# A change to a kernel

A Trainium2 kernel in raw Bass. Each change is traced through the code before it is run; then its result is given, and at the end why.

## The inputs

From the reference program:

~~~python
kernel_name = 'mk_recurrent_d1_jaxref_r8_b64d6f'
~~~

The reference program's inputs, by name, type and shape:

~~~text
L0_attn_hidden_states: float32 [4, 512, 256]
L0_attn_W_qkv: float32 [256, 8192]
L0_attn_W_z: float32 [256, 4096]
L0_attn_W_b: float32 [256, 32]
L0_attn_W_a: float32 [256, 32]
L0_attn_conv_w: float32 [8192, 4]
L0_attn_dt_bias: float32 [32]
L0_attn_A_log: float32 [32]
L0_attn_norm_w: float32 [128]
L0_attn_W_out: float32 [4096, 256]
L0_ffn_W_router: float32 [8, 256]
L0_ffn_W_sgate: float32 [1, 256]
L0_ffn_Ws_gate_up: float32 [256, 1408]
L0_ffn_Ws_down: float32 [704, 256]
L0_ffn_We_gate_up: float32 [8, 256, 352]
L0_ffn_We_down: float32 [8, 176, 256]
~~~

## The kernel

This version passes the check below. Parts that the changes do not touch are left out, as marked.

~~~python
from contextlib import ExitStack
import numpy as np
import concourse.bass as bass
from concourse import mybir
F32 = mybir.dt.float32
BF16 = mybir.dt.bfloat16
ALU = mybir.AluOpType
ACT = mybir.ActivationFunctionType
AX = mybir.AxisListType
P = 128
BASE = 1
BATCH, T, D = 4, 512, 256
KT = D // P
NV, NK, KC = 32, 16, 4
REP = NV // NK
C = 128
NC_ = T // C
TILES = BATCH * NC_
U = REP * NC_
STEPS = NK * BATCH
UNITS = STEPS * U
E, I_MOE, I_SH = 8, 176, 704
F = E * I_MOE + I_SH
FT = -(-F // P)
NSMALL = 2 * NV + E + 1
LN_EPS, L2_EPS, RMS_EPS = 1e-5, 1e-6, 1e-6
LOG_DECAY_MIN = -110.0
ROUND = 1.5 * 2.0 ** 23
MASKED = -30000.0
LEVELS = (2, 4, 8, 16, 32, 64)
NL = len(LEVELS)
BETA, GAM, NGAM, WSUF, GAMC = range(5)
KINDS = 5
def constants():
    r, c = np.arange(P)[:, None], np.arange(P)[None, :]
    def merge(s):
        return ((r // s) % 2 == 0) & (c // s == r // s + 1)
    parts = [r == c, r <= c, r > c, np.ones((P, P), bool), (c < r) * MASKED, merge(1) * -1.0]
    parts += [merge(s) for s in LEVELS]
    parts += [np.broadcast_to(np.arange(E) - E, (P, E))]
    return np.ascontiguousarray(np.concatenate([np.asarray(x, np.float32) for x in parts], 1))
IDENT, UPTO, AFTER, ONES, HIDE, MERGE1, MERGE2 = (P * k for k in range(7))
IOTA = MERGE2 + NL * P
NCONST = IOTA + E
def prepare_block(nc, x, small_w, decay_rows, keep, g_rows, comb_rows):
    cst, xnT, prep = keep["cst"], keep["xnT"], keep["prep"]
    with ExitStack() as ctx:
        def sb(name, shape, dt=F32):
            return ctx.enter_context(nc.sbuf_tensor(name, shape, dt))
        def sem(name):
            return ctx.enter_context(nc.semaphore(name))
# ... lines 52 to 85 left out
        ps_t = [ctx.enter_context(nc.psum_tensor(f"ps_t{k}", [P, 512], F32)) for k in range(2)]
        ps_s = [ctx.enter_context(nc.psum_tensor(f"ps_s{k}", [P, 512], F32)) for k in range(2)]
        ps_g = [ctx.enter_context(nc.psum_tensor(f"ps_g{k}", [P, 512], F32)) for k in range(4)]
# ... lines 89 to 118 left out
            def link(ins):
                chain[0] += 1
                ins.then_inc(vec, 1)
                dve.wait_ge(vec, chain[0])
# ... lines 123 to 179 left out
            def pick(hot, src):
                link(nc.vector.tensor_reduce(top[:, :], src[:, :, :], AX.X, ALU.max))
                topb = top[:, :].unsqueeze(2).to_broadcast([P, TILES, E])
                link(nc.vector.tensor_tensor(hit[:, :, :], src[:, :, :], topb, ALU.is_equal))
                link(nc.vector.tensor_tensor(hit[:, :, :], hit[:, :, :], iota, ALU.mult))
                link(nc.vector.tensor_reduce(top[:, :], hit[:, :, :], AX.X, ALU.min))
                link(nc.vector.tensor_tensor(hot[:, :, :], iota, topb, ALU.is_equal))
# ... lines 187 to 198 left out
        def _(pool):
            pool.wait_ge(var_ready, 1)
            nc.gpsimd.tensor_tensor(rstd[:, :], var[:, :], expo[:, :], ALU.pow).then_inc(pow_done, 1)
# ... lines 202 to 214 left out
            def units(ap):
                return ap.rearrange("p (s u) -> p s u", u=U)
# ... lines 217 to 274 left out
def ffn_block(nc, wg_dram, wu_dram, wd_dram, keep, comb_rows):
# ... lines 276 to 284 left out
    GROUPS = ((0, 1), (1, 4), (4, 9), (9, FT))
    comb_v = comb_rows.rearrange("(t e) c -> t e c", e=E + 1)
    with ExitStack() as ctx:
        def sb(name, shape, dt=F32):
            return ctx.enter_context(nc.sbuf_tensor(name, shape, dt))
        def sem(name):
            return ctx.enter_context(nc.semaphore(name))
# ... lines 292 to 297 left out
        ps_g = [ctx.enter_context(nc.psum_tensor(f"fps_g{k}", [P, 512], F32)) for k in range(2)]
        ps_u = [ctx.enter_context(nc.psum_tensor(f"fps_u{k}", [P, 512], F32)) for k in range(2)]
        ps_o = [ctx.enter_context(nc.psum_tensor(f"fps_o{k}", [P, 512], F32)) for k in range(2)]
        w_in, wd_in, scale_in = [sem(f"ffn_w_in{k}") for k in range(len(GROUPS))], sem("wd_in"), sem("scale_in")
        g_ps, u_ps, silu_done, prod_done, hid_done = sem("g_ps"), sem("u_ps"), sem("silu_done"), sem("prod_done"), sem("hid_done")
        o_ps, gate_done = sem("o_ps"), sem("gate_done")
        block = ctx.enter_context(nc.Block())
        @block.sync
        def _(sp):
            for k, (j0, j1) in enumerate(GROUPS):
                cols = slice(j0 * P, j1 * P)
                sp.dma_start(wg[:, :, cols], wg_dram[:, :, cols]).then_inc(w_in[k], 16)
                sp.dma_start(wu[:, :, cols], wu_dram[:, :, cols]).then_inc(w_in[k], 16)
            sp.dma_start(wd[:, :, :], wd_dram).then_inc(wd_in, 16)
        @block.gpsimd
        def _(pool):
            with pool.Fori(0, BATCH) as b:
                pool.wait_ge(hid_done, b * FT + BASE)
                for j, p0, p1, e in spans:
                    src = comb_v[bass.ds(b * NC_, NC_), e, :].unsqueeze(0).to_broadcast([p1 - p0, NC_, P])
                    nc.gpsimd.dma_start(scale[p0:p1, j, :].rearrange("p (c t) -> p c t", c=NC_), src).then_inc(scale_in, 16)
        @block.scalar
        def _(act):
            act.sem_inc(silu_done, BASE)
            act.sem_inc(gate_done, BASE)
            with act.Fori(0, BATCH) as b:
                for j in range(FT):
                    act.wait_ge(g_ps, b * FT + j + 1)
                    act.wait_ge(hid_done, b * FT + max(j - 1, 0) + BASE)
                    nc.scalar.activation(silu_g[:, j % 2, :], ps_g[j % 2][:, :], ACT.Silu).then_inc(silu_done, 1)
                for c in range(NC_):
                    act.wait_ge(o_ps, b * NC_ + c + 1 + BASE)
                    nc.scalar.activation(gate[:, bass.ds(b * NC_ + c, 1), :], ps_o[c % 2][:, 0:D],
                                         ACT.Silu).then_inc(gate_done, 1)
# ... lines 332 to 371 left out
def recurrent_block(nc, x, w_in_dram, w_z_dram, w_out_dram, norm_dram, keep, g_rows, out):
    cst, xnT, prep, gate = keep["cst"], keep["xnT"], keep["prep"], keep["gate"]
    with ExitStack() as ctx:
        def sb(name, shape, dt=F32):
            return ctx.enter_context(nc.sbuf_tensor(name, shape, dt))
        def sem(name):
            return ctx.enter_context(nc.semaphore(name))
# ... lines 379 to 397 left out
        conv = sb("conv", [P, 4, T])
# ... lines 399 to 407 left out
        kw = [sb(f"kw{k}", [P, U, P]) for k in range(2)]
        scores = [sb(f"scores{k}", [P, U, C]) for k in range(2)]
# ... lines 410 to 412 left out
        inv = [sb(f"inv{k}", [P, U, C]) for k in range(2)]
        invT = sb("invT", [P, U, C])
        wneg = sb("wneg", [P, U, C])
        state = sb("state", [P, REP * P])
        resid = sb("resid", [P, REP * P])
        from_state = sb("from_state", [P, REP * P])
        upd = sb("upd", [P, REP * P])
# ... lines 420 to 427 left out
        ps = [ctx.enter_context(nc.psum_tensor(f"rps{k}", [P, 512], F32)) for k in range(8)]
        PROJ_BANK = (4, 5, 6, 7)
        ORDER = (1, 2, 3, 0)
        rows_in, cols_in, win_in, wz_in, wout_in, norm_in = (sem(s) for s in ("rows_in", "cols_in", "win_in", "wz_in", "wout_in", "norm_in"))
        init, passed = sem("init"), sem("passed")
        dt_ps, proj_ps, q_ps, k_ps, v_ps, kk_ps, w_ps, x_ps = (
            sem(s) for s in ("dt_ps", "proj_ps", "q_ps", "k_ps", "v_ps", "kk_ps", "w_ps", "x_ps"))
        z_ps, ks_ps, qs_ps, u_ps, o_ps, gT_ps, out_ps = (
            sem(s) for s in ("z_ps", "ks_ps", "qs_ps", "u_ps", "o_ps", "gT_ps", "out_ps"))
        decay_done, conv0_done, mixed_done, ksq_done, qsq_done, v_done, w_done = (
            sem(s) for s in ("decay_done", "conv0_done", "mixed_done", "ksq_done", "qsq_done", "v_done", "w_done"))
        z_done, fs_done, upd_done, osq_done, gT_done, wout_done = (
            sem(s) for s in ("z_done", "fs_done", "upd_done", "osq_done", "gT_done", "wout_done"))
        tap_done, bm1_done, b_done, m_done, kw_done, inv1_done, inv_done = (
            sem(s) for s in ("tap_done", "bm1_done", "b_done", "m_done", "kw_done", "inv1_done", "inv_done"))
        r_done, st_done, o_done, gated_done, acc_done = (sem(s) for s in ("r_done", "st_done", "o_done", "gated_done", "acc_done"))
# ... lines 444 to 446 left out
        WX = 2 * NL
        INV = 4 * NL - 2
        BS = 2 * (NL - 1)
        x_back = [t[:, :, :].rearrange("p a n -> p (a n)")[:, 0:NC_ * D] for t in (decay, bm1, conv, mixed)]
        block = ctx.enter_context(nc.Block())
        def counts(i, b):
            return lambda k: i * (k * BATCH) + k * b + BASE
        @block.sync
        def _(sp):
# ... lines 456 to 459 left out
            with sp.Fori(0, NK) as i:
# ... lines 461 to 466 left out
                for b in range(BATCH):
# ... lines 468 to 476 left out
                    sp.sem_inc(passed, 1)
                    sp.wait_ge(st_done, st_used)
                    sp.sem_inc(passed, 1)
                    sp.wait_ge(fs_done, fs_used)
                    sp.sem_inc(passed, 1)
                    sp.dma_start(cols[b % 2][:, :], prep[:, bass.ds(step, 1), :]).then_inc(cols_in, 16)
                    if b == 0:
                        z_used, out_used = sp.snap(i * (2 * BATCH) + 2 + BASE), sp.snap(i + 1)
                        sp.wait_ge(z_ps, z_used)
                        sp.sem_inc(passed, 1)
                        sp.dma_start(w_z[:, :, :], w_z_dram[bass.ds(i, 1)].rearrange("o p k n -> (o p) k n")).then_inc(wz_in, 16)
# ... lines 488 to 499 left out
        def _(pe):
            ident = cst[:, IDENT:IDENT + P]
            def scan_parts(r, n):
                def read_state(c):
                    pe.wait_ge(st_done, n(5) + (2 * c - 1))
                    pe.wait_ge(upd_done, n(4) + c)
                    pe.wait_ge(o_done, n(4) + c)
                    cs = slice(c * C, (c + 1) * C)
                    nc.tensor.matmul(ps[6][:, 0:REP * P], qkT[r][:, 1, cs], state[:, :], start=True, stop=True).then_inc(ks_ps, 1)
                    nc.tensor.matmul(ps[7][:, 0:REP * P], qkT[r][:, 0, cs], state[:, :], start=True, stop=True).then_inc(qs_ps, 1)
                def solve(c):
                    if c:
                        pe.wait_ge(r_done, n(6) + 2 * c)
                    for g in range(REP):
                        rhs = resid[:, g * P:(g + 1) * P] if c else v[r][:, g * NC_, :]
                        last = nc.tensor.matmul(ps[6][:, g * P:(g + 1) * P], inv[r][:, g * NC_ + c, :], rhs,
                                                start=True, stop=True)
                    last.then_inc(u_ps, 1)
                def attend(c):
                    pe.wait_ge(upd_done, n(4) + c + 1)
                    if c:
                        pe.wait_ge(fs_done, n(6) + 2 * c)
                    for g in range(REP):
                        last = nc.tensor.matmul(ps[7][:, g * P:(g + 1) * P], scores[r][:, g * NC_ + c, :],
                                                upd[:, g * P:(g + 1) * P], start=True, stop=True)
                    if c < NC_ - 1:
                        for g in range(REP):
                            last = nc.tensor.matmul(ps[7][:, (REP + g) * P:(REP + g + 1) * P], kw[r][:, g * NC_ + c, :],
                                                    upd[:, g * P:(g + 1) * P], start=True, stop=True)
                    last.then_inc(o_ps, 1)
                return read_state, solve, attend
            def gated_transpose(n, g):
                pe.wait_ge(gated_done, n(8) + 8)
                pe.wait_ge(inv_done, n(INV) + INV)
                for c in range(NC_):
                    last = nc.tensor.transpose(ps[2 + g][:, c * C:(c + 1) * C], gated[:, c, g * P:(g + 1) * P], ident)
                last.then_inc(gT_ps, 1)
            def project_out(n, c, loads):
                if c == 0:
                    pe.wait_ge(gT_done, n(2) + 2)
                    pe.wait_ge(wout_done, loads)
                for g in range(REP):
                    last = nc.tensor.matmul(ps[2 + c // 2][:, (c % 2) * D:(c % 2 + 1) * D],
                                            gatedT[:, g, c * C:(c + 1) * C], w_outn[:, g, :],
                                            start=(g == 0), stop=(g == REP - 1))
                if c % 2:
                    last.then_inc(out_ps, 1)
            def project_z(tb, c):
                for m in range(KT):
                    last = nc.tensor.matmul(ps[4 + c // 2][:, (c % 2) * D:(c % 2 + 1) * D],
                                            xnT[:, m, tb * T + c * C:tb * T + (c + 1) * C], w_z[:, m, :],
                                            start=(m == 0), stop=(m == KT - 1))
                if c % 2:
                    last.then_inc(z_ps, 1)
            def merge_w(n, lv, g):
                if lv == 0:
                    pe.wait_ge(bs0_done, n(2))
                    pe.wait_ge(inv1_done, n(2))
                    pe.wait_ge(m_done, n(2))
                else:
                    pe.wait_ge(bs_done, n(BS) + 2 * (lv - 1) + g + 1)
                    pe.wait_ge(inv_done, n(INV) + 4 * (lv - 1) + 2 * g + 2)
                for c in range(NC_):
                    last = nc.tensor.matmul(ps[g][:, c * C:(c + 1) * C], bs[g][lv % 2][:, c, :],
                                            invT[:, g * NC_ + c, :], start=True, stop=True)
                last.then_inc(w_ps, 1)
            def merge_x(n, lv, g, r):
                pe.wait_ge(w_done, n(WX) + 2 * lv + g + 1)
                if lv == 0:
                    pe.wait_ge(x1_done, n(2))
                    pe.wait_ge(acc_done, n(2))
                for c in range(NC_):
                    u = g * NC_ + c
                    last = nc.tensor.matmul(ps[2 + g][:, c * C:(c + 1) * C], wneg[:, u, :], inv[r][:, u, :], start=True, stop=True)
                if lv == NL - 2:
                    for c in range(NC_):
                        u = g * NC_ + c
                        last = nc.tensor.matmul(ps[g][:, c * C:(c + 1) * C], inv[r][:, u, :], wneg[:, u, :], start=True, stop=True)
                last.then_inc(x_ps, 1)
            for s in (dt_ps, proj_ps, q_ps, k_ps, v_ps, kk_ps, w_ps, x_ps,
                      z_ps, ks_ps, qs_ps, u_ps, o_ps, gT_ps, out_ps):
                pe.sem_inc(s, BASE)
            pe.wait_ge(init, 5)
            with pe.Fori(0, NK) as i:
                for b in range(BATCH):
                    p, r = b % 2, 1 - b % 2
                    n = counts(i, b)
                    read_state, solve, attend = scan_parts(r, n)
                    def differences():
                        pe.wait_ge(rows_in, n(32) - BASE + 32)
                        pe.wait_ge(z_done, n(2))
                        for g in range(REP):
                            nc.tensor.matmul(ps[4 + g][:, :], identb[:, :], hide[:, :, :].rearrange("p c t -> p (c t)"),
                                             start=True, stop=False)
                            for c in range(NC_):
                                at = slice((g * NC_ + c) * C, (g * NC_ + c + 1) * C)
                                last = nc.tensor.matmul(ps[4 + g][:, c * C:(c + 1) * C], lrow[:, at], rrow[:, at],
                                                        start=False, stop=(c == NC_ - 1))
                            last.then_inc(dt_ps, 1)
                    def project(j):
                        if j < 2:
                            pe.wait_ge(decay_done, n(2) + j + 1)
                        else:
                            pe.wait_ge(upd_done, n(4))
                            pe.wait_ge(o_done, n(4))
                        if j == ORDER[0]:
                            pe.wait_ge(win_in, i * 16 + 16)
                        for m in range(KT):
                            last = nc.tensor.matmul(ps[PROJ_BANK[j]][:, :], w_in[:, m * 4 * P + j * P:m * 4 * P + (j + 1) * P],
                                                    xnT[:, m, b * T:(b + 1) * T], start=(m == 0), stop=(m == KT - 1))
                        last.then_inc(proj_ps, 1)
                    def by_token(j):
                        pe.wait_ge(mixed_done, n(4) + ORDER.index(j) + 1)
                        src = qkT[p][:, j, :] if j < 2 else mixed[:, j - 2, :]
                        for c in range(NC_):
                            last = nc.tensor.transpose(ps[PROJ_BANK[j]][:, c * C:(c + 1) * C], src[:, c * C:(c + 1) * C], ident)
                        last.then_inc((q_ps, k_ps, v_ps, v_ps)[j], 1)
                    def k_products(j):
                        pe.wait_ge(w_done, n(WX) + WX)
                        pe.wait_ge(mixed_done, n(4) + 4)
                        for c in range(NC_):
                            cs = slice(c * C, (c + 1) * C)
                            last = nc.tensor.matmul(ps[j][:, cs], qkT[p][:, 1, cs], qkT[p][:, 1 - j, cs], start=True, stop=True)
                        last.then_inc(kk_ps, 1)
                    differences()
                    for lv in range(NL):
                        merge_w(n, lv, 0)
                        merge_w(n, lv, 1)
                        if lv == 0:
                            project(1)
                        if lv == 2:
                            by_token(1)
                        if lv == 3:
                            by_token(2)
                        if lv == 4:
                            by_token(0)
                        merge_x(n, lv, 0, r)
                        merge_x(n, lv, 1, r)
                        if lv == 0:
                            project(2)
                        if lv == 1:
# ... lines 641 to 646 left out
                    k_products(1)
                    pe.wait_ge(inv_done, n(INV) + INV)
                    pe.wait_ge(v_done, n(2) + 2)
                    loads = i + (1 if b < 2 else 2)
# ... lines 651 to 655 left out
                    read_state(1)
                    pe.wait_ge(qsq_done, n(1) + 1)
                    pe.wait_ge(wz_in, (i + (1 if b == 0 else 2)) * 16)
                    project_z(tb, 0)
                    solve(1)
# ... lines 661 to 677 left out
            for lv in range(NL):
# ... lines 679 to 681 left out
                merge_x(n, lv, 1, 1)
            pe.wait_ge(inv_done, n(INV) + INV)
            pe.wait_ge(z_done, n(2))
            for g in range(REP):
# ... lines 686 to 704 left out
        def _(act):
            def col(r, kind, u):
                return cols[r][:, kind * U + u:kind * U + u + 1]
            def chunks(ap):
                return ap.rearrange("p (c t) -> p c t", c=NC_)
            def scan_parts(r, n):
                def take_updates(c):
                    act.wait_ge(u_ps, n(4) + c + 1)
                    act.wait_ge(o_ps, n(4) + c)
                    for g in range(REP):
                        last = nc.scalar.activation(upd[:, g * P:(g + 1) * P], ps[6][:, g * P:(g + 1) * P], ACT.Copy,
                                                    scale=beta_k2[r][:, g * NC_ + c:g * NC_ + c + 1])
                    last.then_inc(upd_done, 1)
                def take_state_part(c):
                    act.wait_ge(qs_ps, n(3) + c)
                    act.wait_ge(o_done, n(4) + c)
                    for g in range(REP):
                        nc.scalar.activation(from_state[:, g * P:(g + 1) * P], ps[7][:, g * P:(g + 1) * P], ACT.Copy,
                                             scale=col(r, GAM, g * NC_ + c)).then_inc(fs_done, 1)
                def squares(c):
                    act.wait_ge(o_done, n(4) + c + 1)
                    if c == 0:
                        act.wait_ge(o_pow, n(4))
                        act.wait_ge(gT_ps, n(2) + 2)
                    for g in range(REP):
                        u = g * NC_ + c
                        last = nc.scalar.activation(gated[:, c, g * P:(g + 1) * P], o[:, c, g * P:(g + 1) * P], ACT.Square,
                                                    accum_out=o_sq[:, u:u + 1])
                    last.then_inc(osq_done, 1)
                return take_updates, take_state_part, squares
            def take_transposes(n):
                act.wait_ge(out_ps, n(2))
                for g in range(REP):
                    act.wait_ge(gT_ps, n(2) + g + 1)
                    nc.scalar.activation(gatedT[:, g, :], ps[2 + g][:, :], ACT.Copy).then_inc(gT_done, 1)
            def gate_z(n, h):
                act.wait_ge(gated_done, n(8) + 8)
                act.wait_ge(z_ps, n(2) + h + 1)
                nc.scalar.activation(z[:, 2 * h:2 * h + 2, :], ps[4 + h][:, :].rearrange("p (c d) -> p c d", c=2),
                                     ACT.Silu).then_inc(z_done, 1)
            def take_w(n, lv, g):
                act.wait_ge(w_ps, n(WX) + 2 * lv + g + 1)
                act.wait_ge(x_ps, n(WX) + max(2 * lv + g - 1, 0))
                nc.scalar.activation(wneg[:, g * NC_:(g + 1) * NC_, :], chunks(ps[g][:, :]), ACT.Copy, scale=-1.0).then_inc(w_done, 1)
            def scale_out_weights(loads):
                act.wait_ge(wout_in, loads * 16)
                nc.scalar.activation(w_outn[:, :, :], w_out[:, :, :], ACT.Copy, scale=norm_w[:, 0:1]).then_inc(wout_done, 1)
# ... lines 752 to 757 left out
            with act.Fori(0, NK) as i:
                for b in range(BATCH):
                    p, r = b % 2, 1 - b % 2
                    n = counts(i, b)
                    take_updates, take_state_part, squares = scan_parts(r, n)
                    def first_tap(j):
                        act.wait_ge(proj_ps, n(4) + ORDER.index(j) + 1)
                        act.wait_ge(mixed_done, n(4))
                        nc.scalar.activation(conv[:, j, :], ps[PROJ_BANK[j]][:, :], ACT.Copy,
                                             scale=w_in[:, KT * 4 * P + j * KC + KC - 1:KT * 4 * P + (j + 1) * KC]).then_inc(conv0_done, 1)
                    def silu(j):
                        act.wait_ge(tap_done, n(12) + 3 * ORDER.index(j) + 3)
                        if j < 2:
                            act.wait_ge(qs_ps, n(3))
                            dst = qkT[p][:, j, :]
                        else:
                            act.wait_ge(v_ps, n(2))
                            dst = mixed[:, j - 2, :]
                        nc.scalar.activation(dst, conv[:, j, :], ACT.Silu).then_inc(mixed_done, 1)
                    def squares_by_token(j):
                        if j:
                            act.wait_ge(k_ps, n(1) + 1)
                            act.wait_ge(k_pow, n(4))
                        else:
                            act.wait_ge(q_ps, n(1) + 1)
                            act.wait_ge(q_pow, n(5))
                        act.wait_ge(o_ps, n(4))
                        sums, done = ((q_sq, qsq_done), (k_sq, ksq_done))[j]
                        for c in range(NC_):
                            last = nc.scalar.activation(kw[p][:, j * NC_ + c, :], ps[4 + j][:, c * C:(c + 1) * C], ACT.Square,
                                                        accum_out=sums[:, c:c + 1])
                        last.then_inc(done, 1)
                    def take_v(j):
                        act.wait_ge(v_ps, n(2) + j + 1)
                        act.wait_ge(k_pow, n(4) + 4)
                        for c in range(NC_):
                            last = nc.scalar.activation(v[p][:, j * NC_ + c, :], ps[6 + j][:, c * C:(c + 1) * C], ACT.Copy,
                                                        scale=k_norm[:, c:c + 1])
                        last.then_inc(v_done, 1)
# ... lines 797 to 799 left out
                    for g in range(REP):
                        act.wait_ge(dt_ps, n(2) + g + 1)
                        nc.scalar.activation(decay[:, g * NC_:(g + 1) * NC_, :], chunks(ps[4 + g][:, :]), ACT.Exp).then_inc(decay_done, 1)
                    if b == 2:
                        act.wait_ge(out_ps, n(2))
                        scale_out_weights(i + 2)
                    for lv in range(NL):
# ... lines 807 to 817 left out
                            first_tap(0)
                        if lv == 3:
                            silu(3)
                            silu(0)
                        if lv == 4:
                            take_v(0)
                            squares_by_token(0)
                    take_v(1)
                    take_updates(0)
                    take_transposes(n)
                    take_state_part(1)
                    take_updates(1)
                    gate_z(n, 0)
                    squares(0)
# ... lines 832 to 854 left out
        def _(dve):
            def col(r, kind, u):
                return cols[r][:, kind * U + u:kind * U + u + 1]
            def chunks(ap):
                return ap.rearrange("p (c t) -> p c t", c=NC_)
            def scan_parts(r, n):
                def residual(c):
                    dve.wait_ge(ks_ps, n(3) + c)
                    dve.wait_ge(u_ps, n(4) + c)
                    for g in range(REP):
                        u = g * NC_ + c
                        nc.vector.scalar_tensor_tensor(resid[:, g * P:(g + 1) * P], ps[6][:, g * P:(g + 1) * P],
                                                       col(r, NGAM, u), v[r][:, u, :], ALU.mult, ALU.add).then_inc(r_done, 1)
                def output(c):
                    dve.wait_ge(o_ps, n(4) + c + 1)
                    if c < NC_ - 1:
                        dve.wait_ge(st_done, n(5) + max(2 * c - 1, 0))
                        if c:
                            for g in range(REP):
                                part = slice(g * P, (g + 1) * P)
                                nc.vector.scalar_tensor_tensor(state[:, part], state[:, part], col(r, GAMC, g * NC_ + c),
                                                               ps[7][:, (REP + g) * P:(REP + g + 1) * P],
                                                               ALU.mult, ALU.add).then_inc(st_done, 1)
                        else:
                            nc.vector.tensor_copy(state[:, :], ps[7][:, REP * P:2 * REP * P]).then_inc(st_done, 1)
                    if c:
                        dve.wait_ge(fs_done, n(6) + 2 * c)
                        nc.vector.tensor_tensor(o[:, c, :], ps[7][:, 0:REP * P], from_state[:, :], ALU.add).then_inc(o_done, 1)
                    else:
                        dve.wait_ge(osq_done, n(4))
                        nc.vector.tensor_copy(o[:, c, :], ps[7][:, 0:REP * P]).then_inc(o_done, 1)
                return residual, output
            def gating(n, g):
                dve.wait_ge(o_pow, n(4))
                dve.wait_ge(o_done, n(4))
                dve.wait_ge(z_done, n(2))
                dve.wait_ge(gT_ps, n(2))
                for c in range(NC_):
                    u = g * NC_ + c
                    part = slice(g * P, (g + 1) * P)
                    nc.vector.scalar_tensor_tensor(gated[:, c, part], o[:, c, part], o_r[:, u:u + 1], z[:, c, part],
                                                   ALU.mult, ALU.mult).then_inc(gated_done, 1)
            def add_out(n, tb, h):
                dve.wait_ge(out_ps, n(2) + h + 1)
                at = slice(tb * NC_ + 2 * h, tb * NC_ + 2 * h + 2)
                nc.vector.tensor_tensor(acc[:, at, :], ps[2 + h][:, :].rearrange("p (c d) -> p c d", c=2),
                                        acc[:, at, :], ALU.add).then_inc(acc_done, 1)
            def update_inverse(n, lv, g, r):
                us = slice(g * NC_, (g + 1) * NC_)
                dve.wait_ge(x_ps, n(WX) + 2 * lv + g + 1)
                if lv:
                    dve.wait_ge(inv_done, n(INV) + 4 * (lv - 1) + 2 * g + 2)
                nc.vector.tensor_tensor(inv[r][:, us, :], chunks(ps[2 + g][:, :]), inv[r][:, us, :], ALU.add).then_inc(inv_done, 1)
                if lv < NL - 2:
                    dve.wait_ge(inv_done, n(INV) + 4 * lv + 2 * g + 1)
                    nc.vector.transpose(invT[:, us, :], inv[r][:, us, :]).then_inc(inv_done, 1)
                elif lv == NL - 2:
                    nc.vector.tensor_tensor(invT[:, us, :], chunks(ps[g][:, :]), invT[:, us, :], ALU.add).then_inc(inv_done, 1)
            for s in (tap_done, bm1_done, b_done, m_done, kw_done, inv1_done, inv_done,
                      r_done, st_done, o_done, gated_done, acc_done):
                dve.sem_inc(s, BASE)
            nc.vector.memset(lrow[:, :], 1.0)
            nc.vector.memset(rrow[:, :], 1.0).then_inc(init, 1)
            for t in (acc, qkT[1], v[1], kw[1], scores[1], inv[1], invT, bmat, o, z, bs[0][0], bs[0][1], bs[1][0], bs[1][1]):
# ... lines 919 to 931 left out
            with dve.Fori(0, NK) as i:
                for b in range(BATCH):
# ... lines 934 to 936 left out
                    def taps(j):
                        for t in range(KC - 1):
                            shift = KC - 1 - t
                            k = 4 * KT * P + j * KC + t
                            if t == 0:
                                dve.wait_ge(conv0_done, n(4) + ORDER.index(j) + 1)
                            else:
                                dve.wait_ge(tap_done, n(12) + 3 * ORDER.index(j) + t)
                            nc.vector.scalar_tensor_tensor(conv[:, j, shift:T], ps[PROJ_BANK[j]][:, 0:T - shift], w_in[:, k:k + 1],
                                                           conv[:, j, shift:T], ALU.mult, ALU.add).then_inc(tap_done, 1)
                    def b_of_head(g, part):
                        dst, scale, done = ((bm1, decay1, bm1_done), (bmat, decay, b_done))[part]
                        for c in range(NC_):
                            u = g * NC_ + c
                            nc.vector.scalar_tensor_tensor(dst[:, u, :], ps[0][:, c * C:(c + 1) * C], beta_k2[p][:, u:u + 1],
                                                           scale[:, u, :], ALU.mult, ALU.mult).then_inc(done, 1)
                    def scores_of_head(g):
                        us = slice(g * NC_, (g + 1) * NC_)
                        dve.wait_ge(kk_ps, n(2) + 2)
                        nc.vector.tensor_tensor(scores[p][:, us, :], chunks(ps[1][:, :]), decay[:, us, :], ALU.mult).then_inc(m_done, 1)
                    def decayed_k(g):
                        for c in range(NC_):
                            u = g * NC_ + c
                            nc.vector.tensor_scalar(kw[p][:, u, :], ps[5][:, c * C:(c + 1) * C], col(p, WSUF, u), None,
                                                    ALU.mult).then_inc(kw_done, 1)
                    def first_transpose(g):
                        us = slice(g * NC_, (g + 1) * NC_)
                        dve.wait_ge(x1_done, n(2) + g + 1)
                        nc.vector.transpose(invT[:, us, :], inv[p][:, us, :]).then_inc(inv1_done, 1)
                    for lv in range(NL):
                        update_inverse(n, lv, 0, r)
                        update_inverse(n, lv, 1, r)
                        if lv == 0:
                            taps(1)
                            gating(n, 0)
                        if lv == 1:
                            taps(2)
                            gating(n, 1)
                        if lv == 2:
                            taps(3)
                        if lv == 3:
                            taps(0)
                    dve.wait_ge(cols_in, n(16) - BASE + 16)
                    dve.wait_ge(ksq_done, n(1) + 1)
                    dve.wait_ge(qsq_done, n(1) + 1)
                    decayed_k(0)
                    decayed_k(1)
                    output(0)
                    dve.wait_ge(kk_ps, n(2) + 1)
                    dve.wait_ge(decay_done, n(2) + 2)
                    dve.wait_ge(d1_done, n(2) + 2)
                    dve.wait_ge(k_pow, n(4) + 4)
# ... lines 989 to 1003 left out
                    output(3)
                    dve.wait_ge(w_ps, n(WX) + WX)
                    first_transpose(0)
                    first_transpose(1)
# ... lines 1008 to 1032 left out
            for b in range(BATCH):
                row = acc[:, b * NC_:(b + 1) * NC_, :].rearrange("p c d -> p (c d)")
                nc.vector.tensor_tensor(row, row, x_back[b], ALU.add).then_inc(final, 1)
        @block.gpsimd
        def _(pool):
            def output_norms(n, r):
                pool.wait_ge(osq_done, n(4) + 4)
                pool.wait_ge(gated_done, n(8) + 8)
                nc.gpsimd.tensor_tensor(o_t[:, :], o_sq[:, :], q_mean2[r][:, :], ALU.mult).then_inc(o_pow, 1)
                pool.wait_ge(o_pow, n(4) + 1)
                nc.gpsimd.tensor_tensor(o_t[:, :], o_t[:, :], eps8[:, :], ALU.add).then_inc(o_pow, 1)
                pool.wait_ge(o_pow, n(4) + 2)
                nc.gpsimd.tensor_tensor(o_n[:, :], o_t[:, :], mhalf8[:, :], ALU.pow).then_inc(o_pow, 1)
                pool.wait_ge(o_pow, n(4) + 3)
                nc.gpsimd.tensor_tensor(o_r[:, :], o_n[:, :], q_scale[r][:, :], ALU.mult).then_inc(o_pow, 1)
            def masked(dst, src, g, at):
                mask = cst[:, at:at + P].unsqueeze(1).to_broadcast([P, NC_, P])
                return nc.gpsimd.tensor_tensor(dst, src[:, g * NC_:(g + 1) * NC_, :], mask, ALU.mult)
            def mask_level(n, lv, g):
                pool.wait_ge(w_ps, n(WX) + (2 * (lv - 2) + g + 1 if lv > 1 else 0))
                masked(bs[g][lv % 2][:, :, :], bmat, g, MERGE2 + lv * P).then_inc(bs_done, 1)
# ... lines 1054 to 1060 left out
                    def two_heads(small):
                        return small[:, :].unsqueeze(1).to_broadcast([P, REP, NC_])
                    def by_head(row):
                        return row.rearrange("p (g c) -> p g c", g=REP)
                    def k_norms():
                        pool.wait_ge(ksq_done, n(1) + 1)
                        pool.wait_ge(v_done, n(2))
                        pool.wait_ge(upd_done, n(4))
                        pool.wait_ge(cols_in, n(16) - BASE + 16)
                        nc.gpsimd.tensor_tensor(k_t[:, :], k_sq[:, :], eps8[:, 0:NC_], ALU.add).then_inc(k_pow, 1)
                        pool.wait_ge(k_pow, n(4) + 1)
                        nc.gpsimd.tensor_tensor(k_norm[:, :], k_t[:, :], half4[:, :], ALU.pow).then_inc(k_pow, 1)
                        nc.gpsimd.tensor_tensor(k_inv2[:, :], k_t[:, :], mone4[:, :], ALU.pow).then_inc(k_pow, 1)
                        pool.wait_ge(k_pow, n(4) + 3)
                        nc.gpsimd.tensor_tensor(by_head(beta_k2[p][:, :]), by_head(cols[p][:, BETA * U:(BETA + 1) * U]),
                                                two_heads(k_inv2), ALU.mult).then_inc(k_pow, 1)
                    def q_norms():
                        pool.wait_ge(qsq_done, n(1) + 1)
                        nc.gpsimd.tensor_tensor(q_t[:, :], q_sq[:, :], eps8[:, 0:NC_], ALU.add).then_inc(q_pow, 1)
                        pool.wait_ge(q_pow, n(5) + 1)
                        nc.gpsimd.tensor_tensor(q_rinv[:, :], q_t[:, :], mhalf8[:, 0:NC_], ALU.pow).then_inc(q_pow, 1)
                        pool.wait_ge(q_pow, n(5) + 2)
                        nc.gpsimd.tensor_tensor(by_head(q_scale[p][:, :]), two_heads(q_rinv), by_head(scale8[:, :]),
                                                ALU.mult).then_inc(q_pow, 1)
                        nc.gpsimd.tensor_tensor(q_t[:, :], q_rinv[:, :], q_rinv[:, :], ALU.mult).then_inc(q_pow, 1)
                        pool.wait_ge(q_pow, n(5) + 4)
                        nc.gpsimd.tensor_tensor(by_head(q_mean2[p][:, :]), two_heads(q_t), by_head(inv128[:, :]),
                                                ALU.mult).then_inc(q_pow, 1)
# ... lines 1089 to 1116 left out
_INS = ["x", "small_w", "decay_rows", "consts", "ffn_gate", "ffn_up", "ffn_down", "w_in", "w_z", "w_out", "norm_w"]
def program(nc, a, out):
    with ExitStack() as ctx:
        def sb(name, shape):
            return ctx.enter_context(nc.sbuf_tensor(name, shape, F32))
# ... lines 1122 to 1128 left out
        g_rows = nc.dram_tensor("g_rows", [4, UNITS * C], F32).ap()
        comb_rows = nc.dram_tensor("comb_rows", [TILES * (E + 1), P], F32).ap()
# ... lines 1131 to 1133 left out
def kernel(**inputs):
# ... lines 1135 to 1137 left out
    def rows(w):
        return w.reshape(KT, P, -1).transpose(1, 0, 2)
    def padded(w):
        return np.concatenate([w, np.zeros((FT * P - F,) + w.shape[1:], w.dtype)])
    def by_unit(row):
        return np.broadcast_to(row.reshape(NK, 1, REP, 1), (NK, BATCH, REP, NC_)).reshape(UNITS)
# ... lines 1144 to 1151 left out
    def up_or_gate(k):
        return padded(np.concatenate([gu_e[:, :, k * I_MOE:(k + 1) * I_MOE].transpose(0, 2, 1).reshape(E * I_MOE, D),
                                      gu_s[:, k * I_SH:(k + 1) * I_SH].T])).T
# ... lines 1155 to 1170 left out
    for name in _INS:
        arr = np.ascontiguousarray(data[name])
        arrays[f"in_{name}"] = arr
        aps[name] = nc.dram_tensor(f"in_{name}", arr.shape, mybir.dt.from_np(arr.dtype), kind="ExternalInput").ap()
    out = nc.dram_tensor("out", [BATCH, T, D], F32, kind="ExternalOutput").ap()
# ... lines 1176 to 1179 left out
~~~

## The check

Each version is built for the chip and then run in the instruction-level simulator with its race detector on. The run must end, and the outputs must be finite and agree with the reference within bounds. A version can fail by a data race, a semaphore race, a deadlock, NaN or inf, wrong values, a read of memory that it has not written, or a refusal by the build. The simulator fills memory that was never written with NaN and refuses most reads of bytes that still belong to an earlier tile.

## Change 1, to the kernel above

~~~diff
--- before.py
+++ after.py
@@ -432,8 +432,8 @@
         init, passed = sem("init"), sem("passed")
         dt_ps, proj_ps, q_ps, k_ps, v_ps, kk_ps, w_ps, x_ps = (
             sem(s) for s in ("dt_ps", "proj_ps", "q_ps", "k_ps", "v_ps", "kk_ps", "w_ps", "x_ps"))
-        z_ps, ks_ps, qs_ps, u_ps, o_ps, gT_ps, out_ps = (
-            sem(s) for s in ("z_ps", "ks_ps", "qs_ps", "u_ps", "o_ps", "gT_ps", "out_ps"))
+        y_ps, z_ps, ks_ps, qs_ps, u_ps, s_ps, o_ps, gT_ps, out_ps = (
+            sem(s) for s in ("y_ps", "z_ps", "ks_ps", "qs_ps", "u_ps", "s_ps", "o_ps", "gT_ps", "out_ps"))
         decay_done, conv0_done, mixed_done, ksq_done, qsq_done, v_done, w_done = (
             sem(s) for s in ("decay_done", "conv0_done", "mixed_done", "ksq_done", "qsq_done", "v_done", "w_done"))
         z_done, fs_done, upd_done, osq_done, gT_done, wout_done = (
@@ -503,9 +503,9 @@
                 def read_state(c):
                     pe.wait_ge(st_done, n(5) + (2 * c - 1))
                     pe.wait_ge(upd_done, n(4) + c)
-                    pe.wait_ge(o_done, n(4) + c)
                     cs = slice(c * C, (c + 1) * C)
                     nc.tensor.matmul(ps[6][:, 0:REP * P], qkT[r][:, 1, cs], state[:, :], start=True, stop=True).then_inc(ks_ps, 1)
+                    pe.wait_ge(o_done, n(4) + c)
                     nc.tensor.matmul(ps[7][:, 0:REP * P], qkT[r][:, 0, cs], state[:, :], start=True, stop=True).then_inc(qs_ps, 1)
                 def solve(c):
                     if c:
@@ -519,13 +519,14 @@
                     pe.wait_ge(upd_done, n(4) + c + 1)
                     if c:
                         pe.wait_ge(fs_done, n(6) + 2 * c)
+                    if c < NC_ - 1:
+                        for g in range(REP):
+                            last = nc.tensor.matmul(ps[6][:, (REP + g) * P:(REP + g + 1) * P], kw[r][:, g * NC_ + c, :],
+                                                    upd[:, g * P:(g + 1) * P], start=True, stop=True)
+                        last.then_inc(s_ps, 1)
                     for g in range(REP):
                         last = nc.tensor.matmul(ps[7][:, g * P:(g + 1) * P], scores[r][:, g * NC_ + c, :],
                                                 upd[:, g * P:(g + 1) * P], start=True, stop=True)
-                    if c < NC_ - 1:
-                        for g in range(REP):
-                            last = nc.tensor.matmul(ps[7][:, (REP + g) * P:(REP + g + 1) * P], kw[r][:, g * NC_ + c, :],
-                                                    upd[:, g * P:(g + 1) * P], start=True, stop=True)
                     last.then_inc(o_ps, 1)
                 return read_state, solve, attend
             def gated_transpose(n, g):
@@ -558,7 +559,7 @@
                     pe.wait_ge(m_done, n(2))
                 else:
                     pe.wait_ge(bs_done, n(BS) + 2 * (lv - 1) + g + 1)
-                    pe.wait_ge(inv_done, n(INV) + 4 * (lv - 1) + 2 * g + 2)
+                    pe.wait_ge(inv_done, n(INV) + 4 * (lv - 1) + 2 * g + (2 if lv < NL - 1 else 1))
                 for c in range(NC_):
                     last = nc.tensor.matmul(ps[g][:, c * C:(c + 1) * C], bs[g][lv % 2][:, c, :],
                                             invT[:, g * NC_ + c, :], start=True, stop=True)
@@ -568,16 +569,19 @@
                 if lv == 0:
                     pe.wait_ge(x1_done, n(2))
                     pe.wait_ge(acc_done, n(2))
-                for c in range(NC_):
-                    u = g * NC_ + c
-                    last = nc.tensor.matmul(ps[2 + g][:, c * C:(c + 1) * C], wneg[:, u, :], inv[r][:, u, :], start=True, stop=True)
+                if lv == NL - 1:
+                    pe.wait_ge(inv_done, n(INV) + 4 * (lv - 1) + 2 * g + 2)
                 if lv == NL - 2:
                     for c in range(NC_):
                         u = g * NC_ + c
                         last = nc.tensor.matmul(ps[g][:, c * C:(c + 1) * C], inv[r][:, u, :], wneg[:, u, :], start=True, stop=True)
+                    last.then_inc(y_ps, 1)
+                for c in range(NC_):
+                    u = g * NC_ + c
+                    last = nc.tensor.matmul(ps[2 + g][:, c * C:(c + 1) * C], wneg[:, u, :], inv[r][:, u, :], start=True, stop=True)
                 last.then_inc(x_ps, 1)
             for s in (dt_ps, proj_ps, q_ps, k_ps, v_ps, kk_ps, w_ps, x_ps,
-                      z_ps, ks_ps, qs_ps, u_ps, o_ps, gT_ps, out_ps):
+                      y_ps, z_ps, ks_ps, qs_ps, u_ps, s_ps, o_ps, gT_ps, out_ps):
                 pe.sem_inc(s, BASE)
             pe.wait_ge(init, 5)
             with pe.Fori(0, NK) as i:
@@ -631,7 +635,7 @@
                             by_token(1)
                         if lv == 3:
                             by_token(2)
-                        if lv == 4:
+                        if lv == 5:
                             by_token(0)
                         merge_x(n, lv, 0, r)
                         merge_x(n, lv, 1, r)
@@ -763,6 +767,8 @@
                     def first_tap(j):
                         act.wait_ge(proj_ps, n(4) + ORDER.index(j) + 1)
                         act.wait_ge(mixed_done, n(4))
+                        act.wait_ge(ksq_done, n(1))
+                        act.wait_ge(qsq_done, n(1))
                         nc.scalar.activation(conv[:, j, :], ps[PROJ_BANK[j]][:, :], ACT.Copy,
                                              scale=w_in[:, KT * 4 * P + j * KC + KC - 1:KT * 4 * P + (j + 1) * KC]).then_inc(conv0_done, 1)
                     def silu(j):
@@ -781,10 +787,9 @@
                         else:
                             act.wait_ge(q_ps, n(1) + 1)
                             act.wait_ge(q_pow, n(5))
-                        act.wait_ge(o_ps, n(4))
                         sums, done = ((q_sq, qsq_done), (k_sq, ksq_done))[j]
                         for c in range(NC_):
-                            last = nc.scalar.activation(kw[p][:, j * NC_ + c, :], ps[4 + j][:, c * C:(c + 1) * C], ACT.Square,
+                            last = nc.scalar.activation(conv[:, j, c * C:(c + 1) * C], ps[4 + j][:, c * C:(c + 1) * C], ACT.Square,
                                                         accum_out=sums[:, c:c + 1])
                         last.then_inc(done, 1)
                     def take_v(j):
@@ -821,8 +826,8 @@
                             silu(0)
                         if lv == 4:
                             take_v(0)
-                            squares_by_token(0)
-                    take_v(1)
+                            take_v(1)
+                    squares_by_token(0)
                     take_updates(0)
                     take_transposes(n)
                     take_state_part(1)
@@ -866,17 +871,18 @@
                         nc.vector.scalar_tensor_tensor(resid[:, g * P:(g + 1) * P], ps[6][:, g * P:(g + 1) * P],
                                                        col(r, NGAM, u), v[r][:, u, :], ALU.mult, ALU.add).then_inc(r_done, 1)
                 def output(c):
-                    dve.wait_ge(o_ps, n(4) + c + 1)
                     if c < NC_ - 1:
+                        dve.wait_ge(s_ps, n(3) + c + 1)
                         dve.wait_ge(st_done, n(5) + max(2 * c - 1, 0))
                         if c:
                             for g in range(REP):
                                 part = slice(g * P, (g + 1) * P)
                                 nc.vector.scalar_tensor_tensor(state[:, part], state[:, part], col(r, GAMC, g * NC_ + c),
-                                                               ps[7][:, (REP + g) * P:(REP + g + 1) * P],
+                                                               ps[6][:, (REP + g) * P:(REP + g + 1) * P],
                                                                ALU.mult, ALU.add).then_inc(st_done, 1)
                         else:
-                            nc.vector.tensor_copy(state[:, :], ps[7][:, REP * P:2 * REP * P]).then_inc(st_done, 1)
+                            nc.vector.tensor_copy(state[:, :], ps[6][:, REP * P:2 * REP * P]).then_inc(st_done, 1)
+                    dve.wait_ge(o_ps, n(4) + c + 1)
                     if c:
                         dve.wait_ge(fs_done, n(6) + 2 * c)
                         nc.vector.tensor_tensor(o[:, c, :], ps[7][:, 0:REP * P], from_state[:, :], ALU.add).then_inc(o_done, 1)
@@ -901,15 +907,16 @@
                                         acc[:, at, :], ALU.add).then_inc(acc_done, 1)
             def update_inverse(n, lv, g, r):
                 us = slice(g * NC_, (g + 1) * NC_)
-                dve.wait_ge(x_ps, n(WX) + 2 * lv + g + 1)
                 if lv:
                     dve.wait_ge(inv_done, n(INV) + 4 * (lv - 1) + 2 * g + 2)
+                if lv == NL - 2:
+                    dve.wait_ge(y_ps, n(2) + g + 1)
+                    nc.vector.tensor_tensor(invT[:, us, :], chunks(ps[g][:, :]), invT[:, us, :], ALU.add).then_inc(inv_done, 1)
+                dve.wait_ge(x_ps, n(WX) + 2 * lv + g + 1)
                 nc.vector.tensor_tensor(inv[r][:, us, :], chunks(ps[2 + g][:, :]), inv[r][:, us, :], ALU.add).then_inc(inv_done, 1)
                 if lv < NL - 2:
                     dve.wait_ge(inv_done, n(INV) + 4 * lv + 2 * g + 1)
                     nc.vector.transpose(invT[:, us, :], inv[r][:, us, :]).then_inc(inv_done, 1)
-                elif lv == NL - 2:
-                    nc.vector.tensor_tensor(invT[:, us, :], chunks(ps[g][:, :]), invT[:, us, :], ALU.add).then_inc(inv_done, 1)
             for s in (tap_done, bm1_done, b_done, m_done, kw_done, inv1_done, inv_done,
                       r_done, st_done, o_done, gated_done, acc_done):
                 dve.sem_inc(s, BASE)
@@ -967,19 +974,19 @@
                         update_inverse(n, lv, 0, r)
                         update_inverse(n, lv, 1, r)
                         if lv == 0:
+                            gating(n, 0)
                             taps(1)
-                            gating(n, 0)
                         if lv == 1:
                             taps(2)
-                            gating(n, 1)
                         if lv == 2:
                             taps(3)
                         if lv == 3:
                             taps(0)
-                    dve.wait_ge(cols_in, n(16) - BASE + 16)
-                    dve.wait_ge(ksq_done, n(1) + 1)
-                    dve.wait_ge(qsq_done, n(1) + 1)
-                    decayed_k(0)
+                        if lv == 4:
+                            gating(n, 1)
+                            dve.wait_ge(cols_in, n(16) - BASE + 16)
+                            dve.wait_ge(ksq_done, n(1) + 1)
+                            decayed_k(0)
                     decayed_k(1)
                     output(0)
                     dve.wait_ge(kk_ps, n(2) + 1)
~~~

### Trace

1. Inventory of the hunks.
 - Semaphores `y_ps` and `s_ps` are added.
 - `read_state`: the `o_done` wait moves between the ks matmul (ps[6]) and the qs matmul (ps[7]).
 - `attend`: the state products go first, into ps[6][:,256:512], signalled by `s_ps`; then the ps[7] products.
 - `merge_w`: at lv 5 the `inv_done` offset is 1, not 2.
 - `merge_x`: new `inv_done` wait at lv 5; at lv 4 the ps[g] product goes first, with `y_ps`.
 - PE `by_token(0)` moves from lv 4 to lv 5.
 - ACT `first_tap` waits on `ksq_done` and `qsq_done`. `squares_by_token` writes its scrap into `conv[:, j]`, not `kw[p]`, and loses an `o_ps` wait.
 - `take_v(1)` moves into lv 4, `squares_by_token(0)` after the loop.
 - DVE `output` reads ps[6]; `update_inverse` does invT before inv at lv 4; `gating` and `decayed_k(0)` move; a `qsq_done` wait goes.

2. Counts of the new semaphores. PE adds BASE=1 to both. `y_ps` rises once per g at lv 4, two per step. DVE waits `n(2) + g + 1`: 2 and 3 in step 0, 4 and 5 in step 1. `s_ps` rises for c=0,1,2, three per step; DVE waits `n(3) + c + 1`: 2,3,4, then 5,6,7. The 64 scans of the loop follow the same formula. Both match.

3. `inv_done` within a step, INV=22. Levels 0..3 give 16. Level 4 gives 17 (invT g0), 18 (inv g0), 19 (invT g1), 20 (inv g1). Level 5 gives 21, 22. `merge_w(5,g)` waits for 17+2g, exactly the invT write, and that add is also the last read of ps[g]. Does `merge_x(5,g)` see new inv? Its wait is 18+2g, the inv add, which also frees ps[2+g]. Both are exact.

4. Level 4 more closely. The ps[g] product needs ACT to have finished reading ps[g]: `pe.wait_ge(w_done, n(WX) + 2 * lv + g + 1)`. DVE then writes invT after `y_ps`. Does PE still read invT? `merge_w(4,0)` and `merge_w(4,1)` were issued earlier, and the Trainium skill (TensorE page) states that matmuls start and complete in program order, so `y_ps` covers them. The inv add waits for `x_ps`, now on the later ps[2+g] product, so both readers of inv are finished. `take_w(5,g)` overwrites wneg after `x_ps` 9+g, which is `merge_x(4,g)` with both products. Closed.

5. Bank 6 in the scan, c=0. `solve(0)` writes the left half; ACT reads it and raises `upd_done`; `attend(0)` waits for `n(4)+1`, so ACT has left the bank before the right half is written. DVE waits for `s_ps` and copies to state. Next PE writer of bank 6: `read_state(1)`, with `st_done` `n(5)+1`, that copy. For c=1 the adds make `st_done` 3, and `read_state(2)` waits for 3; for c=2 they make 5, and `read_state(3)` waits for 5. The left half read by `residual(c)` closes through `r_done` in `solve(c)`, before `attend(c)`. The PSUM page's rule, guarding by bank and not by address, is met. Every matmul here has `start=True, stop=True`, so clearing bits across the bank harms no open group.

6. The early ks matmul. Does it need `o_done`? It writes only ps[6] and reads state and qkT; `o_done` protects ps[7], read by `output(c-1)`, and the wait stands before the qs matmul. Could DVE overwrite state while the qs matmul reads it? `output(c)` writes state after `s_ps` of `attend(c)`, issued after qs on PE. Closed by PE order. `upd` is rewritten only after `o_ps`, still the final increment of `attend`.

7. Scrap in conv. `squares_by_token(1)` waits for `k_ps`; PE raised that after `mixed_done` for silu(1), the last reader of conv row 1, and `tap_done` precedes the silu. Row 0 has the same chain through `q_ps`. The next `first_tap` waits for `ksq_done` and `qsq_done` at `n(1)`, all earlier squares. Step 0 needs 1, the BASE value. The final load through `x_back` also writes conv; its waits are left out. What is printed: `take_updates(0)` follows the q squares on ACT's strict FIFO queue, so a load after the step's scan is behind them.

8. Removed `o_ps` and `qsq_done` waits. kw[p] is now written only by `decayed_k`. Its former reader is the previous step's `attend`; DVE already waited for that step's fourth `o_ps` in `output(3)`. Bank 5 needs the k squares finished: `dve.wait_ge(ksq_done, n(1) + 1)` remains before `decayed_k(0)`. Bank 4 is not read there. Legal columns and operands are unchanged.

9. Could the moves deadlock? PE issues `by_token(0)` at lv 5 after both `merge_w`; its `mixed_done` 4 comes from ACT lv 3. ACT runs the q squares after the level loop, so it no longer holds lv 5 for `q_ps`. `take_v(1)` at lv 4 needs `by_token(3)` on PE no later than lv 4, or at least ahead of `merge_x(5)`. That call is in the omitted lines, as is Pool's place for `q_norms`, which must not block `mask_level(5)`. Nothing printed shows such a cycle. `k_pow` and `cols_in` were already needed by `take_v(0)` at lv 4, so `decayed_k(0)` adds no new dependence of that kind. The k squares belong to ACT's omitted lines up to lv 2, since the later printed levels do not have them.

10. Gating. `gating(n,0)` before `taps(1)` waits only for prior-step values: `o_pow`, `o_done`, `z_done`, `gT_ps`. `gating(n,1)` at lv 4 still precedes `output(0)`, the next writer of o. Overwriting z and o_r waits for `gated_done` 8, in `gate_z` and `output_norms`. `gated_transpose` waits for the same 8 and for `inv_done` 22, so it follows the levels. Closed.

11. v[p] in `take_v(1)`: the previous scan's readers finished before that step's `u_ps` 4, consumed by ACT's own `take_updates(3)`. Bank 7 is held until PE's `v_done` 2 before the scan. First-use data: ps[6]'s right half is written by `attend(0)` before its read, and state by the c=0 copy.

12. Forecast: a pass. The riskiest new access is DVE reading ps[6][:,256:512] in a bank PE soon rewrites; `pe.wait_ge(st_done, n(5) + (2 * c - 1))` closes it. The remaining doubt is the omitted position of `by_token(3)`, of `q_norms`, and of the closing x load.

Verdict before the run: it passes the check (chance of passing: 85 in 100).

### Result

The version passed the check.

## Why change 1 passed

A near version failed with a data race:

~~~text
PsumBankConflict: PSUM bank conflict (core 0): DVE READ(rps7) and the earlier PE WRITE(rps7) both use PSUM bank 7, partitions 0-31, and nothing orders them: the earlier instruction is PE instruction #778 and engine DVE is only synchronized with PE instructions through #776.
Prior Instruction I-1753 :  PE Matmult out=[dt.float32@rps7_set+128:[[512, 128], [1, 128]]] in=[dt.float32@upd_set+128:[[256, 128], [1, 128]], dt.float32@scores1_set+512:[[1024, 128], [1, 128]]] start_tensor_calc=True stop_tensor_calc=True tile_size=(128, 128) tile_position=(0, 0)  update:S[o_ps]++1
[cut]
~~~

From that version to this one:

~~~diff
--- before.py
+++ after.py
@@ -522,5 +522,5 @@
                     if c < NC_ - 1:
                         for g in range(REP):
-                            last = nc.tensor.matmul(ps[7][:, (REP + g) * P:(REP + g + 1) * P], kw[r][:, g * NC_ + c, :],
+                            last = nc.tensor.matmul(ps[6][:, (REP + g) * P:(REP + g + 1) * P], kw[r][:, g * NC_ + c, :],
                                                     upd[:, g * P:(g + 1) * P], start=True, stop=True)
                         last.then_inc(s_ps, 1)
@@ -879,8 +879,8 @@
                                 part = slice(g * P, (g + 1) * P)
                                 nc.vector.scalar_tensor_tensor(state[:, part], state[:, part], col(r, GAMC, g * NC_ + c),
-                                                               ps[7][:, (REP + g) * P:(REP + g + 1) * P],
+                                                               ps[6][:, (REP + g) * P:(REP + g + 1) * P],
                                                                ALU.mult, ALU.add).then_inc(st_done, 1)
                         else:
-                            nc.vector.tensor_copy(state[:, :], ps[7][:, REP * P:2 * REP * P]).then_inc(st_done, 1)
+                            nc.vector.tensor_copy(state[:, :], ps[6][:, REP * P:2 * REP * P]).then_inc(st_done, 1)
                     dve.wait_ge(o_ps, n(4) + c + 1)
                     if c:
~~~

The easiest place to break is the new early signal. `attend` raises `s_ps` after the `kw` products, and PE goes straight on to write ps[7][:,0:256] while DVE may already read the state part in `output(c)`.

The near version kept the state part in ps[7]. Its message names DVE READ(rps7) against PE #778, whose `upd` offset 128 and `scores1` offset 512 are g=1, c=0, with `update:S[o_ps]`. DVE was synchronized only through #776, likely the second `kw` product that raises `s_ps`. So the read is likely the c=0 `tensor_copy`, which stands before `dve.wait_ge(o_ps, ...)`. The columns were disjoint, but the bank was one. The PSUM page's rule decides: guard by bank × quadrant, not by address.

Here both the products and the read use `ps[6][:, (REP + g) * P:...]`, so the concurrent writes are in another bank. The next PE write of bank 6 is the ks matmul, behind `pe.wait_ge(st_done, n(5) + (2 * c - 1))`: offsets 1, 3, 5 for c = 1, 2, 3, exactly the counts after each state update. ACT left bank 6 before `upd_done`. In the old kernel, `output` waited for `o_ps`, after all the ps[7] products, before reading any of it.

On a chip. No chip run of this version is shown, and a pass in the simulator leaves that open.

The trace in hindsight. Step 5 decided it: it tracks bank 6 through `upd_done`, `s_ps` and `st_done`, and its counts 1, 3, 5 recount correctly. It applies the by-bank rule without naming the ps[7] writes that overlap the read.

Step 8, "kw[p] is now written only by `decayed_k`", is too wide: the initial list also holds `kw[1]`. Inside the loop it holds, and the conclusion stands.

Steps 7 and 9 rested on left-out lines: the closing load into `conv`, the place of `by_token(3)`, of `q_norms` and of the k squares. The pass settles in the simulator that these neither race nor deadlock there. The other counts (22 for `inv_done`, 9+g for `x_ps`, 2 to 7 for `s_ps`) recount correctly.

To carry over. When a signal is moved ahead of later matmuls so that another engine reads sooner, check which PSUM bank those later matmuls write, not which columns, and find the wait that holds the next write to the bank being read.
